# A change to a kernel

A Trainium2 kernel in raw Bass. Each change is traced through the code before it is run; then its result is given, and at the end why.

## The inputs

From the reference program:

~~~python
kernel_name = 'mk_conv_preact_d2_conv_nchw64_r2_238195'
~~~

The reference program's inputs, by name, type and shape:

~~~text
x: float32 [4, 32, 128, 128]
L0_conv_W_in: float32 [255, 32]
L0_conv_W_dw: float32 [85, 1, 3, 3]
L0_conv_fft_weight: float32 [85, 1, 1, 8, 5]
L0_conv_W_out: float32 [32, 85]
L1_conv_W_in: float32 [255, 32]
L1_conv_W_dw: float32 [85, 1, 3, 3]
L1_conv_fft_weight: float32 [85, 1, 1, 8, 5]
L1_conv_W_out: float32 [32, 85]
~~~

## The kernel

This version passes the check below. Parts that the changes do not touch are left out, as marked.

~~~python
from contextlib import ExitStack
import numpy as np
import concourse.bass as bass
import concourse.mybir as mybir
F32 = mybir.dt.float32
F16 = mybir.dt.float16
I32 = mybir.dt.int32
ALU = mybir.AluOpType
ACT = mybir.ActivationFunctionType
AX = mybir.AxisListType
LAYERS = 2
B, C, H, W = 4, 32, 128, 128
HID = 85
P = 8
Q = 4
BW = W // Q
TH, TW = 16, 8
PIX = TH * TW
STRIPS = BW // TW
TPS = H // TH
TPI = STRIPS * TPS
LT = B * TPI
TILES = LAYERS * LT
ALL = LAYERS * B * STRIPS
SC = (H + 2) * TW
SW = H * TW
IW = H * BW
GC = Q * HID
XS = 16.0
WS = 32.0
BS = 256.0
US = 1 / 128
SS = XS * WS
EPS = 1e-5
HI, LO = 0, 1
LEAD = 2
DRAIN = 3
# ... lines 38 to 43 stand in the diff
KH = P * (P // 2 + 1)
A, BB, T = range(3)
KINDS = 3
GROUPS = [((HI, 0, HI), (HI, 1, HI)),
          ((HI, 0, LO), (HI, 1, LO)),
          ((LO, 0, HI), (LO, 1, HI)),
          ((HI, -1, HI), (HI, -1, LO))]
PASSES = [(A, -1), (A, 0), (A, 1), (BB, -1), (BB, 0), (BB, 1), (T, -1)]
NPASS = len(PASSES)
# ... lines 53 to 60 left out
PIECES = ((0, 72), (72, H))
# ... lines 62 to 72 left out
def build(nc, x_in, edges_in, w_raw, w_fft, w_out, waves, squares, fold, sums, y_out):
    ctx = ExitStack()
    with ctx:
        def sb(name, shape, dt=F32):
            return ctx.enter_context(nc.sbuf_tensor(name, shape, dt))
        def sem(name):
            return ctx.enter_context(nc.semaphore(name))
        x = sb("x", [128, B, H, BW])
        edge1 = sb("edge1", [128, B, 2, H])
        out_edge = sb("out_edge", [128, H])
        xn = sb("xn", [128, H, TW + 2])
        parts = [sb(f"parts{i}", [128, 2, 3, SC], F16) for i in range(2)]
        stack = [sb(f"stack{i}", [128, KINDS, Q, SC], F16) for i in range(2)]
        yo = [sb(f"yo{i}", [128, SW]) for i in range(2)]
        edge = [yo[0][:, :].rearrange("p (b s h) -> p b s h", b=B, s=2), edge1]
        waves_sb = sb("waves", [128, 2, 128], F16)
        bas, inv = waves_sb[:, 0, :], waves_sb[:, 1, :]
        id16 = sb("id16", [128, 128], F16)
# ... lines 91 to 101 stand in the diff
        vl = sb("vl", [128, 9, HID], F16)
        wh = sb("wh", [128, 3 * HID], F16)
        wl = sb("wl", [128, 3 * HID], F16)
        amax = sb("amax", [128, LAYERS, 3])
        top = sb("top", [3, LAYERS])
        spread = sb("spread", [3, LAYERS, 3])
        tops = sb("tops", [128, LAYERS, 2])
        p2 = sb("p2", [128, LAYERS, 2])
        ip2 = sb("ip2", [128, LAYERS, 2])
# ... lines 111 to 117 stand in the diff
        gathered = sb("gathered", [128, Q, 2 * STRIPS * 6])
        apart = gathered
        inside = sb("inside", [128, 2])
        mv = sb("mv", [128, len(STATS), 2])
        ve = sb("ve", [128, 1])
        power = sb("power", [128, 1])
        nr = sb("nr", [128, 3])
        rstd = sb("rstd", [128, len(STATS)])
        rstd_edge = sb("rstd_edge", [128, len(STATS), 2])
        table = sb("table", [128, 1])
        xt = sb("xt", [128, PAIR, 2, 128], F16)
        xf = sb("xf", [128, 2, 2, GROUP * 128], F16)
        xs = sb("xs", [3 * C, HELD, Q, GROUP * 128], F16)
        g = sb("g", [128, 2, GC])
        y32 = sb("y32", [128, 2, GC])
        yh = sb("yh", [128, 2, GC], F16)
# ... lines 134 to 144 stand in the diff
        s_id = sem("s_id")
        s_waves = sem("s_waves")
# ... lines 147 to 152 stand in the diff
        s_x1 = sem("s_x1")
        s_rows = {strip: sem(f"s_rows{strip}") for strip in ROWS_BESIDE}
        s_edge_in = [sem(f"s_edge_in{i}") for i in range(2)]
        s_zero = sem("s_zero")
        s_amax = sem("s_amax")
        s_turned = sem("s_turned")
        s_spread = sem("s_spread")
        s_top = sem("s_top")
        s_fold = sem("s_fold")
# ... lines 162 to 189 left out
        s_stk = [[sem(f"s_stk_{kind}{i}") for kind in ("pairs", "thirds")] for i in range(2)]
        s_act_thirds = [sem(f"s_act_thirds{i}") for i in range(2)]
        s_first = [[[sem(f"s_first_{by}_{kind}_{i}") for kind in ("pairs", "thirds")] for by in ("sp", "pool", "act")]
                   for i in range(len(PIECES))]
        s_id16 = sem("s_id16")
        s_xt_made = sem("s_xt_made")
        s_xt = sem("s_xt")
        s_dft = sem("s_dft")
        s_xfh = sem("s_xfh")
# ... lines 199 to 204 stand in the diff
        s_yl = sem("s_yl")
        s_gate = sem("s_gate")
# ... lines 207 to 215 stand in the diff
        def need(eng, semaphore, value):
            if value > 0:
                eng.wait_ge(semaphore, value)
        def steps():
            return range(-LEAD, TILES + DRAIN)
        def live(i, offset):
            return 0 <= i + offset < TILES
        def layer(tile):
            return tile // LT
# ... lines 225 to 234 left out
        def load_pair(eng, strip, load, loaded, a=0, z=SC):
            k, q = load
            (part, dx, _), (part2, dx2, _) = GROUPS[k]
            src = parts[strip % 2][C * q:C * q + C, part, dx + 1:dx2 + 2, a:z]
            if dx2 == dx:
                src = src.broadcast_to([C, 2, z - a])
            eng.dma_start(stack[strip % 2][C * k:C * k + C, A:BB + 1, q, a:z], src).then_inc(loaded, 16)
        def load_third(eng, strip, load, loaded, a=0, z=SC):
            k, q = load
            z = min(z, SC - TW * k)
            eng.dma_start(stack[strip % 2][C * k:C * k + C, T, q, a:z],
                          parts[strip % 2][C * q:C * q + C, LO, 0, a + TW * k:z + TW * k]).then_inc(loaded, 16)
        def load_strip(eng, strip):
            need(eng, s_s, (strip - 1) * TPS)
# ... lines 249 to 270 left out
        def load_rows(sp, strip, n):
            if n in ROWS_BESIDE.get(strip, {}):
                b, part = ROWS_BESIDE[strip][n]
                rows = H // (2 * STRIPS)
                sp.dma_start(x[:, b, rows * part:rows * part + rows, :].rearrange("p r w -> p (r w)"),
                             x_in[:, b * IW + rows * BW * part:b * IW + rows * BW * (part + 1)]).then_inc(s_rows[strip], 16)
        def send(sp, e):
            l, b = STATS[e]
            sp.wait_ge(s_st, e + 1 - JOINED)
            sp.dma_start(sums[e], st[l][:, :, :].rearrange("p a b -> p (a b)")).then_inc(s_sent, 16)
        def gather(sp, e):
            sp.wait_ge(s_sent, 16 * (e + 1 - JOINED))
            sp.wait_ge(s_mv, e)
            for q in range(Q):
                sp.dma_start(gathered[C * q:C * q + C, :, :],
# ... lines 286 to 288 left out
        def load_piece(eng, piece, by):
            (hi, lo, thirds), loaded = FIRST_LOADS[piece][by], s_first[piece][by]
            first, last = PIECES[piece]
            a, z = (TW * (1 + first) if first else 0), (TW * (1 + last) if last < H else SC)
# ... lines 293 to 306 left out
            for load in thirds:
                load_third(eng, 0, load, loaded[1], a - 2 * TW if a else 0, z - 2 * TW if z < SC else SC)
# ... lines 309 to 314 left out
        def loads_at(h, q):
            return {2: (3, 4, 4, 5), 3: (6, 7, 7, 8)}[h][q] if h < 4 else GROUP * h - 7 + q
        turning = {turns_at(p): p for p in range(2, PAIRS)}
        transforming = {transforms_at(p): p for p in range(2, PAIRS)}
        leaving = {leaves_at(h): h for h in range(1, GROUPS_OF_TILES)}
        leaving_high = {leaves_at(h) - (1 if h >= 4 else 0): h for h in range(1, GROUPS_OF_TILES)}
# ... lines 321 to 333 left out
        def load_row(eng, h, q, k, loaded):
            need(eng, s_z, GROUP * (h - HELD + 1))
            eng.wait_ge((s_xfh, s_xfl)[SPECTRA[k]], h + 1)
            eng.dma_start(xs[C * k:C * k + C, h % HELD, q, :],
                          xf[C * q:C * q + C, h % 2, SPECTRA[k], :]).then_inc(loaded, 16)
        def load_spectrum(eng, h, q, loaded):
            for k in range(3):
                load_row(eng, h, q, k, loaded)
        def store(sp, strip):
            at = (strip - B * STRIPS) * SW
            sp.wait_ge(s_res, (strip + 1) * TPS // OUT)
            sp.dma_start(y_out[:, at:at + SW], yo[strip % 2][:, :]).then_inc(s_out[strip % 2], 16)
        @block.sync
        def _(sp):
            for k in range(STRIPS):
                rows = H // STRIPS
                sp.dma_start(x[:, 0, rows * k:rows * k + rows, :].rearrange("p r w -> p (r w)"),
                             x_in[:, rows * BW * k:rows * BW * (k + 1)]).then_inc(s_x0[k], 16)
            sp.dma_start(raw[0][:, :], w_raw[0]).then_inc(s_w[0], 16)
# ... lines 353 to 359 stand in the diff
            for piece in range(len(PIECES)):
                load_piece(sp, piece, 0)
            for q in (0, 1):
                load_spectrum(sp, 1, q, s_xs_first[1][0])
            for strip in range(1, ALL):
                load_strip(sp, strip)
                if strip == 1:
                    sp.dma_start(edge[0][:, 1:B, :, :], edges_in[:, 1:B, :, :]).then_inc(s_edge_in[1], 16)
                if strip >= B * STRIPS + 2:
                    store(sp, strip - 2)
            for strip in (ALL - 2, ALL - 1):
                store(sp, strip)
            for parity in s_out:
                sp.wait_ge(parity, 16 * B * STRIPS // 2)
        @block.tensor
        def _(pe):
            mm = nc.tensor.matmul
            pe.wait_ge(s_id, 16)
            def weights(l, turned, folded):
                pe.wait_ge(s_amax, l + 1)
                nc.tensor.transpose(turned, amax[:, l, :], id32).then_inc(s_turned, 1)
                if l == 0:
                    pe.wait_ge(s_fold_in, 16)
                mm(folded, fold_sb[:, :], fft[l][:, :], start=True, stop=True).then_inc(s_fold, 1)
            def spread_out(l, everywhere):
                pe.wait_ge(s_spread, l + 1)
                mm(everywhere, ones[:, :], spread[:, l, :], start=True, stop=True).then_inc(s_top, 1)
            def join(e):
                pe.wait_ge(s_apart, e + 1)
                mm(ps_o[:, 0:Q * 2 * STRIPS * 6], same, apart[:, :, :].rearrange("p q n -> p (q n)"),
                   start=True, stop=True).then_inc(s_joined, 1)
            join(0)
# ... lines 392 to 402 stand in the diff
                need(pe, s_xt, p if p != 1 else 0)
                bank = ps_s[1] if p == 1 else ps_xt
                for j in range(PAIR):
                    at = TW + PIX * ((PAIR * p + j) % TPS)
                    for part in (HI, LO):
                        col = 128 * (2 * j + part)
                        m = mm(bank[:, col:col + 128], parts[strip % 2][:, part, 1, at:at + PIX], id16[:, :],
                               start=True, stop=True)
                m.then_inc(s_xt_made, 1)
            def transform(p):
                pe.wait_ge(s_xt, p + 1)
                if p % 2 == 0:
                    need(pe, s_xfl, p // 2)
                turned_pixels = xts[1] if p == 1 else xt
                for j in range(PAIR):
                    out = ps_x[:, 128 * ((PAIR * p + j) % GROUP):128 * ((PAIR * p + j) % GROUP) + 128]
                    mm(out, turned_pixels[:, j, HI, :], bas, start=True, stop=False)
                    m = mm(out, turned_pixels[:, j, LO, :], bas, start=False, stop=True)
# ... lines 421 to 427 left out
            def pixels(kind, i, q, dy, rows=128):
                at = TW * (1 + TH * (i % TPS) + dy)
                return stack[(i // TPS) % 2][0:rows, kind, q, at:at + PIX]
            def conv(i, q):
                w = cw[layer(i)]
                for m, (kind, dy) in enumerate(PASSES):
                    rows = 3 * C if kind == T else 128
                    mm(ps_s[i % 2][:, HID * q:HID * (q + 1)], pixels(kind, i, q, dy, rows), w[0:rows, m, :],
                       start=(q == 0 and m == 0), stop=False)
            def gate(i, bands):
                for q in bands:
                    t = mm(ps_g[:, HID * q:HID * (q + 1)], pixels(A, i, q, 0), pw[layer(i)][:, 1, :],
                           start=(q == 0), stop=(q == Q - 1))
                return t
            def spectra_loaded(h):
                if h == 0:
                    for by in range(2):
                        pe.wait_ge(s_xs_first[0][by], 16 * len(FIRST_SPECTRA[by]))
                elif h == 1:
# ... lines 447 to 453 stand in the diff
                    for by, loads in enumerate(FIRST_LOADS[tile // (TPS // 2)]):
                        need(pe, s_first[tile // (TPS // 2)][by][kind], count(loads, kind))
                elif kind == 0:
                    strip_stacked(pe, strip)
            def begins(tile):
                return tile % TPS == 0 or tile == TPS // 2
            def conv_begins(i):
                if begins(i):
                    stacks_loaded(i, 0)
                    stacks_loaded(i, 1)
                if i % LT == 0:
                    pe.wait_ge(s_projection, PROJECTIONS * (layer(i) + 1))
                    pe.wait_ge(s_taps, TAPS * (layer(i) + 1))
            for i in steps():
                if i > 0 and live(i, 0):
# ... lines 469 to 482 stand in the diff
                if i == 8:
                    spread_out(1, everywhere[1])
                if i == 13:
                    pe.wait_ge(s_res, 2)
                    join(1)
                if live(i, -6) and i % OUT == 2:
                    tile = i - 6
                    k = tile % (2 * OUT)
                    if tile == OUT:
                        pe.wait_ge(s_weff, LAYERS)
                    if tile == 2 * OUT:
# ... lines 494 to 503 stand in the diff
                    if i > 0:
                        conv(i, 1)
                if i in turning and i >= 0:
                    turn(turning[i])
                if live(i, 0):
                    gate(i, range(Q // 2, Q)).then_inc(s_gate, 1)
                    conv(i, 2)
                    conv(i, 3)
                if live(i, 2):
                    if (i + 2) % LT == 0:
                        pe.wait_ge(s_projection, PROJECTIONS * (layer(i + 2) + 1))
                        pe.wait_ge(s_weff, layer(i + 2) + 1)
                    if (i + 2) % GROUP == 0:
                        spectra_loaded((i + 2) // GROUP)
                    need(pe, s_y, i + 2)
                    col = 128 * ((i + 2) % GROUP)
                    for q in range(Q):
                        z = mm(ps_z[:, HID * q:HID * (q + 1)], xs[:, (i + 2) // GROUP % HELD, q, col:col + 128],
                               pw[layer(i + 2)][0:3 * C, 0, :], start=(q == 0), stop=(q == Q - 1))
# ... lines 523 to 531 left out
                if live(i, 0):
                    s, k = ps_s[i % 2], i % 2
                    need(pe, s_yh, i + 1)
                    mm(s[:, 0:GC], inv, yh[:, k, :], start=False, stop=False)
                    need(pe, s_yl, i + 1)
                    mm(s[:, 0:GC], inv, yl[:, k, :], start=False, stop=True).then_inc(s_s, 1)
        @block.scalar
        def _(act):
# ... lines 540 to 542 left out
            def hi_of_projection(l):
                act.wait_ge(s_scaled, l + 1)
                need(act, s_projection, PROJECTIONS * l)
                need(act, s_wl, l)
                nc.scalar.activation(wh[:, :], win[l], ACT.Copy).then_inc(s_wh, 1)
            def hi_of_taps(l):
                act.wait_ge(s_merged, l + 1)
                need(act, s_taps, TAPS * l)
                need(act, s_vl, l)
                nc.scalar.activation(vh[:, :, :].rearrange("p t o -> p (t o)"), wdw[l], ACT.Copy).then_inc(s_vh, 1)
            def rows(group):
                return slice(C * group, C * group + C)
            def projection(l, k):
# ... lines 556 to 558 left out
                nc.scalar.activation(pw[l][rows(k), :, :], w[rows(k), HID:3 * HID].rearrange("p (a o) -> p a o", a=2),
                                     ACT.Copy).then_inc(s_projection, 1)
            def taps(l, kind, k):
# ... lines 562 to 564 left out
                nc.scalar.activation(cw[l][rows(k), 3 * kind:3 * kind + 3, :], (vh, vl)[part][rows(k), dx + 1::3, :],
                                     ACT.Copy).then_inc(s_taps, 1)
            def third(l, k):
                act.wait_ge(s_vh, l + 1)
                nc.scalar.activation(cw[l][rows(k), 6, :], vh[rows(k), 3 * k, :], ACT.Copy).then_inc(s_taps, 1)
# ... lines 570 to 576 left out
            def hi(strip, dx, rows):
                nc.scalar.activation(
                    parts[strip % 2][:, HI, 1 + dx, TW:TW + SW].rearrange("p (r w) -> p r w", w=TW)[:, rows],
                    xn[:, rows, 1 + dx:1 + dx + TW], ACT.Copy).then_inc(s_xh, 1)
            def hi_part(strip, dx):
# ... lines 582 to 585 left out
                hi(strip, dx, slice(0, H))
            act.wait_ge(s_table, 1)
            nc.scalar.activation(table[:, :], table[:, :], ACT.Gelu)
            act.wait_ge(s_zero, 4 + LAYERS)
            def turned_over(p):
                act.wait_ge(s_xt_made, p + 1)
                need(act, s_dft, p if p != 1 else 0)
                nc.scalar.activation((xts[1] if p == 1 else xt[:, :, :, :]).rearrange("p a b n -> p (a b n)"),
                                     (ps_s[1] if p == 1 else ps_xt)[:, :], ACT.Copy).then_inc(s_xt, 1)
            def hi_of_spectrum(h):
                act.wait_ge(s_dft, 2 * h + 2)
                if h in (2, 3):
# ... lines 598 to 604 stand in the diff
            hi(0, ORDER[1], slice(*PIECES[0]))
            turned_over(0)
            turned_over(1)
            hi_of_projection(0)
            hi_of_spectrum(0)
            hi(0, ORDER[2], slice(*PIECES[0]))
            act.wait_ge(s_xn, 4)
            hi(0, ORDER[0], slice(*PIECES[1]))
            hi_of_taps(0)
            for n in range(PROJECTIONS):
                placing(0, n)
            for n in (6, 11, 12, 13, 10):
                placing(0, n)
            load_piece(act, 0, 2)
            hi(0, ORDER[1], slice(*PIECES[1]))
            hi(0, ORDER[2], slice(*PIECES[1]))
# ... lines 621 to 634 stand in the diff
                    turned_over(turning[i])
                if live(i, 2):
                    need(act, s_y, i + 3)
                    need(act, s_s, i + 1)
                    nc.scalar.activation(yh[:, i % 2, :], y32[:, i % 2, :], ACT.Copy).then_inc(s_yh, 1)
                if i == -1:
                    turned_over(turning[i])
                if i < 0:
                    for dx in (ORDER[0:1], ORDER[1:])[i + LEAD]:
                        hi_part(1, dx)
                strip, mine = staged(i, {1: 1, 3: 3, 5: 5}, {2: 1, 3: 3, 5: 5})
# ... lines 646 to 651 stand in the diff
                    need(act, s_s, (strip - 1) * TPS)
                    for load in THIRDS_BY_ACT[i % TPS]:
                        load_third(act, strip, load, s_act_thirds[strip % 2])
                if i == 37:
                    hi_of_projection(1)
                if i == 46:
                    hi_of_taps(1)
                if 70 <= i <= 119 and i % TPS in (TPS - 2, TPS - 1):
                    placing(1, 2 * ((i + 2) // TPS - 9) + (i % TPS == TPS - 1))
        @block.gpsimd
        def _(pool):
# ... lines 663 to 668 left out
            def edge_out(b, side):
                strip = STRIPS * b + (STRIPS - 1) * side
                pool.wait_ge(s_res, (strip + 1) * TPS // OUT)
                need(pool, s_edge, 16 * (2 * b + side))
                nc.gpsimd.tensor_copy(out_edge[:, :], x[:, b, :, (BW - 1) * side]).then_inc(s_out_edge, 1)
            def edge_across(b, side):
                pool.wait_ge(s_out_edge, 2 * b + side + 1)
                if side:
                    dst, src = edge[1][C:128, b, 0, :], out_edge[0:128 - C, :]
                else:
                    pool.wait_ge(s_cleared, 1)
                    dst, src = edge[1][0:128 - C, b, 1, :], out_edge[C:128, :]
                pool.dma_start(dst, src).then_inc(s_edge, 16)
            root(0)
            for piece in range(len(PIECES)):
                load_piece(pool, piece, 1)
            for i in steps():
                if i == 0:
# ... lines 687 to 693 stand in the diff
                    k = i % 2
                    need(pool, s_s, i + 1)
                    need(pool, s_yh, i + 3)
                    nc.gpsimd.tensor_tensor(yl[:, k, :], y32[:, k, :], yh[:, k, :], ALU.subtract).then_inc(s_yl, 1)
                for e, at in AGGREGATING.items():
                    if i == at:
                        root(e)
                strip = (i - 4) // TPS - 1
                if 0 <= strip < B * STRIPS and strip % STRIPS in (0, STRIPS - 1):
# ... lines 703 to 707 left out
        @block.vector
        def _(dve):
            links = [0]
            v = nc.vector
            def link(ins):
                links[0] += 1
                ins.then_inc(s_chain, 1)
                dve.wait_ge(s_chain, links[0])
            def maxima(l):
                dve.wait_ge(s_w[l], 32)
                for k, (rows, w) in enumerate(((128, win[l]), (128, wdw[l]), (KH, fft[l][:, :]))):
                    last = v.tensor_reduce(amax[0:rows, l, k:k + 1], w, AX.X, ALU.max, apply_absolute_value=True)
                last.then_inc(s_amax, 1)
            def turned_maxima(l):
                dve.wait_ge(s_turned, l + 1)
                dve.wait_ge(s_fold, l + 1)
                link(v.tensor_reduce(top[:, l:l + 1], turned[l], AX.X, ALU.max))
                dve.wait_ge(s_id, 16)
                v.tensor_scalar(spread[:, l, :], squares_sb[0:3, 0, 0:3], top[:, l:l + 1], None, ALU.mult).then_inc(s_spread, 1)
            def scales(l):
                dve.wait_ge(s_top, l + 1)
                every = everywhere[l]
                v.tensor_scalar(tops[:, l, 0:1], every[:, 0:1], 1e-30, None, ALU.max)
                link(v.tensor_reduce(tops[:, l, 1:2], every[:, 1:3], AX.X, ALU.max))
                link(v.tensor_scalar(tops[:, l, 1:2], tops[:, l, 1:2], 1e-30, None, ALU.max))
                link(v.tensor_scalar(p2[:, l, :].bitcast(I32), tops[:, l, :].bitcast(I32), 0x7F800000, None,
# ... lines 734 to 740 stand in the diff
                taps = wdw[l].rearrange("p (t o) -> p t o", t=9)
                dve.wait_ge(s_scaled, l + 1)
                v.scalar_tensor_tensor(taps, taps, ip2[:, l, 1:2],
                                       win[l][:, None, 0:HID].broadcast_to([128, 9, HID]),
                                       ALU.mult, ALU.mult).then_inc(s_merged, 1)
            def lo_of_projection(l):
                dve.wait_ge(s_wh, l + 1)
                need(dve, s_projection, PROJECTIONS * l)
                v.tensor_tensor(wl[:, :], win[l], wh[:, :], ALU.subtract).then_inc(s_wl, 1)
            def lo_of_taps(l):
                dve.wait_ge(s_vh, l + 1)
                need(dve, s_taps, TAPS * l)
                v.tensor_tensor(vl[:, :, :], wdw[l].rearrange("p (t o) -> p t o", t=9), vh[:, :, :],
                                ALU.subtract).then_inc(s_vl, 1)
            def spectrum(l):
                dve.wait_ge(s_fold, l + 1)
                v.tensor_scalar(weff[l][:, :], folded[l], ip2[:, l, 1:2], 1.0 / (BS * BS * US),
                                ALU.mult, ALU.mult).then_inc(s_weff, 1)
            def first_taps():
                dve.wait_ge(s_vl, 1)
                for part, groups in ((vh, slice(0, 3 * C)), (vl, slice(C, 2 * C))):
                    last = v.tensor_copy(cw[0][groups, 0:6, :].rearrange("p (k t) o -> p k t o", k=2),
                                         part[groups, :, :].rearrange("p (t d) o -> p d t o", d=3)[:, 1:3, :, :])
                    if part is vh:
                        link(last)
                last.then_inc(s_taps, 6)
            def image_stats(b, n):
                rows = H // (2 * STRIPS)
                if b == 0:
                    dve.wait_ge(s_x0[n // 2], 16)
                elif b == 1:
                    need(dve, s_x1, 16 if n == 0 else 0)
# ... lines 773 to 781 left out
                last = v.bn_stats(st[0][:, n, :], x[:, b, rows * n:rows * n + rows, :].rearrange("p r w -> p (r w)"))
                if n == 2 * STRIPS - 1:
                    if b < JOINED:
                        link(last)
                    else:
                        last.then_inc(s_st, 1)
            def part_bands(b):
                need(dve, s_joined, b)
                v.tensor_tensor(apart[:, :, :],
                                st[0][:, :, :].rearrange("p a b -> p (a b)")[:, None, :].broadcast_to([128, Q, 2 * STRIPS * 6]),
                                own[:, :, None].broadcast_to([128, Q, 2 * STRIPS * 6]), ALU.mult).then_inc(s_apart, 1)
            def half_stats(strip, h):
# ... lines 794 to 797 left out
                last = v.bn_stats(st[1][:, 2 * k + h, :], x[:, b, row:row + H // 2, TW * k:TW * k + TW])
                if h == 1 and k == STRIPS - 1:
                    last.then_inc(s_st, 1)
            def aggregate(e):
                if e < JOINED:
                    dve.wait_ge(s_joined, e + 1)
                    v.bn_aggr(mv[:, e, :], ps_o[:, 0:Q * 2 * STRIPS * 6]).then_inc(s_mv, 1)
# ... lines 805 to 807 left out
            def variance(e):
                dve.wait_ge(s_mv, e + 1)
                v.tensor_scalar(ve[:, :], mv[:, e, 1:2], EPS, None, ALU.add).then_inc(s_var, 1)
            def refine(e):
                dve.wait_ge(s_root, e + 1)
                v.tensor_scalar(nr[:, 1:2], nr[:, 0:1], nr[:, 0:1], ve[:, 0:1], ALU.mult, ALU.mult).then_inc(s_nr1, 1)
            def refine_more(e):
                dve.wait_ge(s_nr1, e + 1)
                v.tensor_scalar(nr[:, 2:3], nr[:, 1:2], -0.5, 1.5, ALU.mult, ALU.add).then_inc(s_nr2, 1)
            def inverse_root(e):
                dve.wait_ge(s_nr2, e + 1)
                v.tensor_scalar(rstd[:, e:e + 1], nr[:, 2:3], nr[:, 0:1], XS, ALU.mult, ALU.mult).then_inc(s_rstd, 1)
            def edge_root(e):
                dve.wait_ge(s_rstd, e + 1)
                v.tensor_scalar(rstd_edge[:, e, :], inside[:, :], rstd[:, e:e + 1], None, ALU.mult).then_inc(s_norm, 1)
            NORMALIZING = [(aggregate, variance), (refine, refine_more), (inverse_root, edge_root)]
            def normalize(strip, rows):
                l, b, k = place(strip)
                e = STATS.index((l, b))
                left, right = (1 if k == 0 else 0), TW + (1 if k == STRIPS - 1 else 2)
                v.tensor_scalar(xn[:, rows, left:right], x[:, b, rows, TW * k + left - 1:TW * k + right - 1],
                                mv[:, e, 0:1], rstd[:, e:e + 1], ALU.subtract, ALU.mult).then_inc(s_xn, 1)
                if k in (0, STRIPS - 1):
# ... lines 831 to 835 left out
                    v.tensor_scalar(xn[:, rows, (TW + 1) * side], edge[l][:, b, side, rows],
                                    mv[:, e, 0:1], rstd_edge[:, e, side:side + 1],
                                    ALU.subtract, ALU.mult).then_inc(s_xn, 1)
            def norm(strip):
# ... lines 840 to 842 left out
                normalize(strip, slice(0, H))
            def norm_piece(piece):
                dve.wait_ge(s_norm, 1)
                normalize(0, slice(*PIECES[piece]))
            def lo(strip, dx, rows):
                part = parts[strip % 2][:, :, 1 + dx, TW:TW + SW].rearrange("p a (r w) -> p a r w", w=TW)
                v.tensor_tensor(part[:, LO, rows], xn[:, rows, 1 + dx:1 + dx + TW], part[:, HI, rows],
                                ALU.subtract).then_inc(s_xl, 1)
            def lo_part(strip, dx):
                dve.wait_ge(s_xn, norms(strip))
                dve.wait_ge(s_xh, splits(strip, ORDER.index(dx)))
                lo(strip, dx, slice(0, H))
            def lo_piece(piece, *shifts):
                dve.wait_ge(s_xn, 2 * piece + 2)
                for dx in shifts:
                    dve.wait_ge(s_xh, len(ORDER) * piece + ORDER.index(dx) + 1)
                    lo(0, dx, slice(*PIECES[piece]))
            def lo_of_spectrum(h):
                dve.wait_ge(s_xfh, h + 1)
                v.scalar_tensor_tensor(xf[:, h % 2, 1, :], ps_x[:, :], US, xf[:, h % 2, 0, :],
# ... lines 863 to 868 stand in the diff
                v.memset(parts[i][:, :, :, SC - TW:SC], 0.0).then_inc(s_zero, 1)
            for l in range(LAYERS):
                v.memset(pw[l][:, :, :], 0.0).then_inc(s_zero, 1)
            link(v.memset(inside[:, :], 1.0))
            v.memset(inside[0:C, 0:1], 0.0)
            v.memset(inside[128 - C:128, 1:2], 0.0)
            link(v.memset(own[:, :], 0.0))
            for q in range(Q):
                last = v.memset(own[C * q:C * q + C, q:q + 1], 1.0)
            link(last)
            dve.wait_ge(s_id, 16)
            v.tensor_copy(id16[:, :], id32).then_inc(s_id16, 1)
# ... lines 881 to 899 left out
            lo_of_spectrum(0)
            lo_piece(0, ORDER[2])
            lo_piece(1, ORDER[0])
            spectrum(0)
            lo_of_taps(0)
            first_taps()
            for i in steps():
                if live(i, -1):
# ... lines 908 to 914 stand in the diff
                    strip, mine = staged(i, {0: 0, 2: 2, 4: 4, 6: 6}, {1: 0, 3: 2, 4: 4, 6: 6})
                    for part in mine:
                        if part == 0:
                            if strip != STRIPS:
                                norm(strip)
                        else:
                            lo_part(strip, ORDER[part // 2 - 1])
                if i == 0:
                    lo_part(1, ORDER[2])
                if i >= 0:
                    split_beside()
                if i == (STRIPS - 2) * TPS:
                    norm(STRIPS)
                if live(i, 2):
                    k = i % 2
                    need(dve, s_z, i + 3)
                    need(dve, s_yl, i + 1)
                    v.tensor_tensor(y32[:, k, :].rearrange("p (q o) -> p q o", q=Q),
# ... lines 933 to 938 stand in the diff
                    row = TH * (tile % TPS)
                    need(dve, s_o, tile // OUT + 1)
                    if l == LAYERS - 1 and tile % TPS == 0:
# ... lines 942 to 950 stand in the diff
                if i == -2:
                    lo_piece(1, *ORDER[1:])
                    norm(1)
                if i == -1:
                    lo_part(1, ORDER[0])
                    lo_part(1, ORDER[1])
                if i == 2:
                    maxima(1)
# ... lines 959 to 975 left out
def fourier():
    yy, xx = np.meshgrid(np.arange(P), np.arange(P), indexing="ij")
    values, heights, sources, seen = [], [], [], set()
    for kh in range(P):
        for kw in range(P // 2 + 1):
# ... lines 981 to 984 left out
            theta = 2 * np.pi * (kh * yy + kw * xx) / P
            src = [(kh, kw), mirror] if kw in (0, P // 2) else [(kh, kw)]
            if mirror == (kh, kw):
                values.append(np.cos(theta))
                heights.append(1 / P)
                sources.append(src[:1])
            else:
                for wave in (np.cos(theta), np.sin(theta)):
                    values.append(wave)
                    heights.append(np.sqrt(2) / P)
                    sources.append(src)
    assert len(values) == P * P
    return [v.reshape(-1) for v in values], heights, sources
def constants():
    values, heights, sources = fourier()
    full = np.zeros((2, PIX, PIX))
    fold = np.zeros((KH, 128))
    for n, (wave, height, src) in enumerate(zip(values, heights, sources)):
        size = np.abs(wave)
        if ((size > 0.1) & (size < 0.9)).any():
            scales = ((1393 / 32, 985 / 32), (1970 / 32, 1393 / 32))
        else:
            scales = ((float(np.float16(BS * height)), 0.0),) * 2
        for way, (one, root) in enumerate(scales):
            held = np.sign(wave) * np.where(size > 0.9, one, np.where(size > 0.1, root, 0.0))
            for half in range(2):
                for p in range(P * P):
                    full[way, (half * P + p // P) * TW + p % P, half * P * P + n] = held[p]
        for kh, kw in src:
            fold[kh * (P // 2 + 1) + kw, [n, P * P + n]] += (BS * height) ** 2 / (scales[0][0] * scales[1][0]) / len(src)
    assert (full == full.astype(np.float16)).all()
    return {"waves": np.stack([full[0], full[1].T], 1).astype(np.float16),
            "squares": np.stack([np.eye(128), np.tile(np.eye(C), (Q, Q))], 1).astype(np.float32),
            "fold": fold.astype(np.float32)}
def kernel(**inputs):
    import concourse.bacc as bacc
    from concourse.bass_utils import run_bass_kernel_spmd
    x = np.asarray(inputs["x"]).reshape(B, C, H, Q, BW).transpose(3, 1, 0, 2, 4)
    edges = np.zeros((Q, C, B, 2, H), x.dtype)
    edges[1:, :, :, 0] = x[:-1, ..., -1]
    edges[:-1, :, :, 1] = x[1:, ..., 0]
    arrays = {"x": np.ascontiguousarray(x).reshape(Q * C, B * IW), "edges": edges.reshape(Q * C, B, 2, H)}
    for l in range(LAYERS):
        raw = {k: np.asarray(inputs[f"L{l}_conv_{k}"]) for k in ("W_in", "W_dw", "fft_weight", "W_out")}
        w_in = np.tile(raw["W_in"].T, (Q, 1))
# ... lines 1030 to 1036 stand in the diff
          for k, a in arrays.items()}
    y = nc.dram_tensor("out_y", (Q * C, B * IW), F32, kind="ExternalOutput").ap()
    sums = [nc.dram_tensor(f"sums{e}", (128, 2 * STRIPS * 6), F32, kind="Internal").ap() for e in range(len(STATS))]
    per_layer = [[ap[f"{k}{l}"] for l in range(LAYERS)] for k in ("w_raw", "w_fft", "w_out")]
    build(nc, ap["x"], ap["edges"], *per_layer, ap["waves"], ap["squares"], ap["fold"], sums, y)
    got = run_bass_kernel_spmd(nc, [{"in_" + k: a for k, a in arrays.items()}], core_ids=[0])
    y = got.results[0]["out_y"].reshape(Q, C, B, STRIPS, H, TW)
    return np.ascontiguousarray(y.transpose(2, 1, 4, 0, 3, 5)).reshape(B, C, H, W)
~~~

## The check

Each version is built for the chip and then run in the instruction-level simulator with its race detector on. The run must end, and the outputs must be finite and agree with the reference within bounds. A version can fail by a data race, a semaphore race, a deadlock, NaN or inf, wrong values, a read of memory that it has not written, or a refusal by the build. The simulator fills memory that was never written with NaN and refuses most reads of bytes that still belong to an earlier tile.

## Change 1, to the kernel above

~~~diff
--- before.py
+++ after.py
@@ -38,6 +38,8 @@
 WARM = (2, 20)
 OUT = 4
 PAIR, GROUP = 2, 4
+BLOCK = 32
+BLOCKS = -(-HID // BLOCK)
 HELD = 3
 PAIRS, GROUPS_OF_TILES = TILES // PAIR, TILES // GROUP
 SPECTRA = (0, 0, 1)
@@ -91,11 +93,11 @@
         squares_sb = sb("squares_sb", [128, 2, 128])
         id32, same = squares_sb[:, 0, :], squares_sb[:, 1, :]
         own = sb("own", [128, Q])
-        turned_results = sb("turned_results", [128, 2 * OUT * Q * 128])
+        turned_results = sb("turned_results", [128, 2 * OUT * Q * BLOCKS * BLOCK])
         raw = [turned_results[:, 0:12 * HID], yo[1][:, 0:12 * HID]]
-        last = turned_results[0:KH, (2 * OUT - 1) * Q * 128:]
+        last = turned_results[0:KH, (2 * OUT - 1) * Q * BLOCKS * BLOCK:]
         fold_sb, fft = last[:, 0:128], [last[:, 128 + HID * i:128 + HID * (i + 1)] for i in range(LAYERS)]
-        ones = turned_results[0:3, (2 * OUT - 1) * Q * 128 + 384:2 * OUT * Q * 128]
+        ones = sb("ones", [3, 128])
         win = [r[:, 0:3 * HID] for r in raw]
         wdw = [r[:, 3 * HID:] for r in raw]
         vh = sb("vh", [128, 9, HID], F16)
@@ -111,7 +113,7 @@
         cw = [sb(f"cw{i}", [128, NPASS, HID], F16) for i in range(LAYERS)]
         pw = [sb(f"pw{i}", [128, 2, HID], F16) for i in range(LAYERS)]
         weff = [sb(f"weff{i}", [128, HID]) for i in range(LAYERS)]
-        wo = [sb(f"wo{i}", [HID, C]) for i in range(LAYERS)]
+        wo = [sb(f"wo{i}", [128, BLOCKS, C]) for i in range(LAYERS)]
         gsc = [sb(f"gsc{i}", [128, 1]) for i in range(LAYERS)]
         osc = [sb(f"osc{i}", [128, 1]) for i in range(LAYERS)]
         st = [sb(f"st{i}", [128, 2 * STRIPS, 6]) for i in range(LAYERS)]
@@ -134,11 +136,14 @@
         yl = sb("yl", [128, 2, GC], F16)
         xts = [xt, yh[:, :, :].rearrange("p k o -> p (k o)")[:, 0:PAIR * 2 * 128].rearrange(
             "p (a b n) -> p a b n", a=PAIR, b=2)]
-        ft = turned_results[0:HID, :].rearrange("p (t q n) -> p t q n", q=Q, n=128)
+        f = sb("f", [128, 2, Q, BLOCKS * BLOCK])
+        ft = turned_results[:, :].rearrange("p (t q b n) -> p t q b n", q=Q, b=BLOCKS, n=BLOCK)
         def bank(name):
             return ctx.enter_context(nc.psum_tensor(name, [128, 512], F32))
         ps_s = [bank("ps_s0"), bank("ps_s1")]
-        ps_xt, ps_x, ps_g, ps_z, ps_ft, ps_o = (bank(n) for n in ("ps_xt", "ps_x", "ps_g", "ps_z", "ps_ft", "ps_o"))
+        ps_xt, ps_x, ps_g, ps_z = (bank(n) for n in ("ps_xt", "ps_x", "ps_g", "ps_z"))
+        ps_os = [bank("ps_o0"), bank("ps_o1")]
+        ps_o = ps_os[0]
         turned = [ps_g[0:3, 0:128], ps_o[0:3, 0:128]]
         folded = [ps_z[:, 8:8 + HID], ps_o[:, 128:128 + HID]]
         everywhere = [ps_z[:, 0:3], ps_o[:, 256:259]]
@@ -147,6 +152,7 @@
         s_fold_in = sem("s_fold_in")
         s_w = [sem(f"s_w{i}") for i in range(LAYERS)]
         s_wo = sem("s_wo")
+        s_wo_scaled = sem("s_wo_scaled")
         s_x0 = [sem(f"s_x0_{i}") for i in range(STRIPS)]
         s_apart = sem("s_apart")
         s_joined = sem("s_joined")
@@ -199,6 +205,7 @@
         s_xfl = sem("s_xfl")
         s_xs_first = [[sem(f"s_xs_first_{by}_{h}") for by in ("sp", "pool")] for h in range(2)]
         s_xs = [sem(f"s_xs{i}") for i in range(HELD)]
+        s_xs_act = [sem(f"s_xs_act{i}") for i in range(HELD)]
         s_z = sem("s_z")
         s_y = sem("s_y")
         s_yh = sem("s_yh")
@@ -207,9 +214,9 @@
         s_gelu = sem("s_gelu")
         s_s = sem("s_s")
         s_f = sem("s_f")
-        s_ftp = sem("s_ftp")
         s_ft = sem("s_ft")
         s_o = sem("s_o")
+        s_o_half = sem("s_o_half")
         s_res = sem("s_res")
         s_out = [sem(f"s_out{i}") for i in range(2)]
         block = ctx.enter_context(nc.Block())
@@ -353,7 +360,7 @@
             sp.dma_start(edge[0][:, 0, :, :], edges_in[:, 0, :, :]).then_inc(s_edge_in[0], 16)
             sp.dma_start(waves_sb[:, :, :], waves).then_inc(s_waves, 16)
             for l in range(LAYERS):
-                sp.dma_start(wo[l][:, :], w_out[l]).then_inc(s_wo, 16)
+                sp.dma_start(wo[l][:, :, :], w_out[l]).then_inc(s_wo, 16)
             sp.dma_start(raw[1][:, :], w_raw[1]).then_inc(s_w[1], 16)
             sp.dma_start(fft[1][:, :], w_fft[1]).then_inc(s_w[1], 16)
             sp.dma_start(x[:, 1, :, :].rearrange("p r w -> p (r w)"), x_in[:, IW:2 * IW]).then_inc(s_x1, 16)
@@ -392,11 +399,10 @@
             weights(0, turned[0], folded[0])
             spread_out(0, everywhere[0])
             pe.wait_ge(s_waves, 16)
-            pe.wait_ge(s_wo, 16 * LAYERS)
             pe.wait_ge(s_id16, 1)
             def warm(n):
                 for _ in range(n):
-                    mm(ps_ft[:, 0:256], bas, waves_sb[:, :, :].rearrange("p a n -> p (a n)"), start=True, stop=True)
+                    mm(ps_os[1][:, 0:256], bas, waves_sb[:, :, :].rearrange("p a n -> p (a n)"), start=True, stop=True)
             def turn(p):
                 strip = PAIR * p // TPS
                 pe.wait_ge(s_xl, (1 if p < 2 else 1 + len(ORDER)) if strip == 0 else splits(strip, 0))
@@ -447,7 +453,8 @@
                     for by in range(2):
                         pe.wait_ge(s_xs_first[1][by], 16 * 2 * 3)
                 else:
-                    pe.wait_ge(s_xs[h % HELD], 16 * 3 * Q * ((h - 2) // HELD + 1))
+                    pe.wait_ge(s_xs[h % HELD], 16 * 3 * (Q - 1) * ((h - 2) // HELD + 1))
+                    pe.wait_ge(s_xs_act[h % HELD], 16 * 3 * ((h - 2) // HELD + 1))
             def stacks_loaded(tile, kind):
                 strip = tile // TPS
                 if strip == 0:
@@ -469,14 +476,6 @@
                     need(pe, s_f, i - 1)
                     conv_begins(i)
                     conv(i, 0)
-                if live(i, -2):
-                    k = i % 2
-                    need(pe, s_f, i - 1)
-                    need(pe, s_ft, i - 2)
-                    for q in range(Q):
-                        t = nc.tensor.transpose(ps_ft[0:HID, q * 128:(q + 1) * 128],
-                                                g[:, k, HID * q:HID * (q + 1)], id32)
-                    t.then_inc(s_ftp, 1)
                 if i == 7:
                     pe.wait_ge(s_res, 1)
                     weights(1, turned[1], folded[1])
@@ -494,10 +493,20 @@
                         pe.wait_ge(s_mv, JOINED)
                     need(pe, s_ft, tile + OUT)
                     need(pe, s_res, tile // OUT)
-                    for q in range(Q):
-                        o = mm(ps_o[C * q:C * q + C, :], wo[layer(tile)][:, :], ft[:, k:k + OUT, q, :],
-                               start=True, stop=True)
-                    o.then_inc(s_o, 1)
+                    if tile % LT == 0:
+                        pe.wait_ge(s_wo_scaled, layer(tile) + 1)
+                    for n in range(2):
+                        if n == 1:
+                            pe.wait_ge(s_o_half, tile // OUT + 1)
+                        for block in range(BLOCKS):
+                            for half in range(2):
+                                rows = slice(BLOCK * (2 * half + n), BLOCK * (2 * half + n + 1))
+                                out = ps_os[half][:, 0:OUT * 2 * BLOCK].rearrange("p (t n x) -> p t n x", n=2, x=BLOCK)
+                                for q in range(Q):
+                                    o = mm(out[C * q:C * q + C, :, n, :], wo[layer(tile)][rows, block, :],
+                                           ft[rows, k:k + OUT, q, block, :],
+                                           start=(block == 0), stop=(block == BLOCKS - 1))
+                        o.then_inc((s_o_half, s_o)[n], 1)
                 if live(i, 0):
                     need(pe, s_gelu, i)
                     gate(i, range(Q // 2))
@@ -598,7 +607,8 @@
                     for by in range(2):
                         act.wait_ge(s_xs_first[h - 2][by], 16 * (len(FIRST_SPECTRA[by]) if h == 2 else 2 * 3))
                 elif h > 3:
-                    act.wait_ge(s_xs[(h - 2) % HELD], 16 * 3 * Q * ((h - 4) // HELD + 1))
+                    act.wait_ge(s_xs[(h - 2) % HELD], 16 * 3 * (Q - 1) * ((h - 4) // HELD + 1))
+                    act.wait_ge(s_xs_act[(h - 2) % HELD], 16 * 3 * ((h - 4) // HELD + 1))
                 nc.scalar.activation(xf[:, h % 2, 0, :], ps_x[:, :], ACT.Copy, scale=US).then_inc(s_xfh, 1)
             act.wait_ge(s_xn, 2)
             hi(0, ORDER[0], slice(*PIECES[0]))
@@ -621,14 +631,9 @@
             for i in steps():
                 if i in leaving_high:
                     hi_of_spectrum(leaving_high[i])
-                if live(i, -2):
-                    need(act, s_ftp, i - 1)
-                    need(act, s_o, (i - 2 - 2 * OUT) // OUT + 1)
-                    nc.scalar.activation(ft[:, (i - 2) % (2 * OUT), :, :].rearrange("p q n -> p (q n)"), ps_ft[0:HID, 0:Q * 128],
-                                         ACT.Copy).then_inc(s_ft, 1)
                 if live(i, 0):
                     need(act, s_gate, i + 1)
-                    need(act, s_ftp, i - 1)
+                    need(act, s_f, i - 1)
                     nc.scalar.activation(g[:, i % 2, :], ps_g[:, 0:GC], ACT.Gelu,
                                          scale=gsc[layer(i)][:, 0:1]).then_inc(s_gelu, 1)
                 if i in turning and i != -1:
@@ -646,6 +651,9 @@
                 if i >= 0:
                     for part in mine:
                         hi_part(strip, ORDER[part // 2])
+                for h in range(2, GROUPS_OF_TILES):
+                    if loads_at(h, Q - 1) == i:
+                        load_spectrum(act, h, Q - 1, s_xs_act[h % HELD])
                 strip = i // TPS + 1
                 if i >= 0 and i % TPS in THIRDS_BY_ACT and strip < ALL:
                     act.wait_ge(s_xl, splits(strip, ORDER.index(-1)))
@@ -687,7 +695,7 @@
                     for q in (2, 3):
                         load_spectrum(pool, 1, q, s_xs_first[1][1])
                 for h in range((i + 4) // GROUP, (i + 7) // GROUP + 1):
-                    for q in range(Q):
+                    for q in range(Q - 1):
                         if 2 <= h < GROUPS_OF_TILES and loads_at(h, q) == i:
                             load_spectrum(pool, h, q, s_xs[h % HELD])
                 if live(i, 2):
@@ -734,7 +742,10 @@
                                      ALU.bitwise_and))
                 link(v.reciprocal(ip2[:, l, :], p2[:, l, :]))
                 v.tensor_scalar(gsc[l][:, :], p2[:, l, 0:1], 1.0 / SS, None, ALU.mult)
-                v.tensor_scalar(osc[l][:, :], p2[:, l, 0:1], p2[:, l, 1:2], 1.0 / SS, ALU.mult, ALU.mult)
+                link(v.tensor_scalar(osc[l][:, :], p2[:, l, 0:1], p2[:, l, 1:2], 1.0 / SS, ALU.mult, ALU.mult))
+                dve.wait_ge(s_wo, 16 * LAYERS)
+                v.tensor_scalar(wo[l][:, :, :].rearrange("p b c -> p (b c)"), wo[l][:, :, :].rearrange("p b c -> p (b c)"),
+                                osc[l][:, 0:1], None, ALU.mult).then_inc(s_wo_scaled, 1)
             def scale(l):
                 v.tensor_scalar(win[l], win[l], ip2[:, l, 0:1], WS, ALU.mult, ALU.mult).then_inc(s_scaled, 1)
             def merge(l):
@@ -863,6 +874,7 @@
                                        ALU.mult, ALU.subtract).then_inc(s_xfl, 1)
             v.memset(table[:, :], 0.0).then_inc(s_table, 1)
             v.memset(ones[:, :], 1.0)
+            v.memset(f[:, :, :, HID:], 0.0)
             link(v.memset(amax[:, :, :], 0.0))
             for i in range(2):
                 v.memset(parts[i][:, :, :, 0:TW], 0.0).then_inc(s_zero, 1)
@@ -908,7 +920,8 @@
                     k = (i - 1) % 2
                     need(dve, s_s, i)
                     need(dve, s_gelu, i)
-                    v.tensor_tensor(g[:, k, :], ps_s[k][:, 0:GC], g[:, k, :], ALU.mult).then_inc(s_f, 1)
+                    v.tensor_tensor(f[:, k, :, 0:HID], ps_s[k][:, 0:GC].rearrange("p (q o) -> p q o", q=Q),
+                                    g[:, k, :].rearrange("p (q o) -> p q o", q=Q), ALU.mult).then_inc(s_f, 1)
                 if i in leaving:
                     lo_of_spectrum(leaving[i])
                 def split_beside():
@@ -933,6 +946,11 @@
                                     ps_z[:, 0:GC].rearrange("p (q o) -> p q o", q=Q),
                                     weff[layer(i + 2)][:, None, :].broadcast_to([128, Q, HID]),
                                     ALU.mult).then_inc(s_y, 1)
+                if live(i, -1):
+                    dve.wait_ge(s_f, i)
+                    need(dve, s_o, (i - 1 - 2 * OUT) // OUT + 1)
+                    v.transpose(ft[:, (i - 1) % (2 * OUT), :, :, :].rearrange("p q b n -> p (q b n)"),
+                                f[:, (i - 1) % 2, :, :].rearrange("p q h -> p (q h)")).then_inc(s_ft, 1)
                 if live(i, -6) and i % OUT == 2:
                     tile = i - 6
                     l, b, k = place(tile // TPS)
@@ -942,9 +960,12 @@
                         need(dve, s_out[k % 2], 16 * ((tile // TPS - B * STRIPS) // 2))
                     xv = x[:, b, row:row + OUT * TH, TW * k:TW * k + TW]
                     staging = yo[k % 2][:, TW * row:TW * (row + OUT * TH)].rearrange("p (r w) -> p r w", w=TW)
-                    v.scalar_tensor_tensor(xv if l + 1 < LAYERS else staging,
-                                           ps_o[:, :].rearrange("p (r w) -> p r w", w=TW),
-                                           osc[l][:, 0:1], xv, ALU.mult, ALU.add).then_inc(s_res, 1)
+                    for half in range(2):
+                        old, new = (r.rearrange("p (t s r) w -> p t s r w", t=OUT, s=2)[:, :, half, :, :]
+                                    for r in (xv, xv if l + 1 < LAYERS else staging))
+                        o = v.tensor_tensor(new, ps_os[half][:, 0:OUT * 2 * BLOCK].rearrange(
+                            "p (t r w) -> p t r w", t=OUT, w=TW), old, ALU.add)
+                    o.then_inc(s_res, 1)
                     if l + 1 < LAYERS:
                         dve.wait_ge(s_res, tile // OUT + 1)
                         half_stats(tile // TPS, tile % TPS // OUT)
@@ -1030,7 +1051,9 @@
         w_dw = np.broadcast_to(raw["W_dw"].reshape(HID, 9).T.reshape(9 * HID), (Q * C, 9 * HID))
         arrays[f"w_raw{l}"] = np.ascontiguousarray(np.concatenate([w_in, w_dw], 1))
         arrays[f"w_fft{l}"] = np.ascontiguousarray(raw["fft_weight"].reshape(HID, -1).T)
-        arrays[f"w_out{l}"] = np.ascontiguousarray(raw["W_out"].T)
+        w_out = np.zeros((BLOCKS * BLOCK, C), np.float32)
+        w_out[0:HID] = raw["W_out"].T
+        arrays[f"w_out{l}"] = np.ascontiguousarray(np.tile(w_out.reshape(BLOCKS, BLOCK, C).transpose(1, 0, 2), (128 // BLOCK, 1, 1)))
     arrays.update(constants())
     nc = bacc.Bacc("TRN2", target_bir_lowering=False, num_devices=1)
     ap = {k: nc.dram_tensor("in_" + k, a.shape, mybir.dt.from_np(a.dtype), kind="ExternalInput").ap()
~~~

### Trace

1. Hunks in order.
- `BLOCK = 32`, `BLOCKS = 3`.
- `turned_results` shrinks to 3072 columns; `last` starts at 2688; `ones` becomes its own tensor.
- `wo[l]` becomes [128, 3, 32].
- New `f` [128, 2, 4, 96]; `ft` is now `p t q b n`; bank `ps_ft` gives way to `ps_os[1]`; `ps_o = ps_os[0]`.
- Semaphores: `s_wo_scaled`, `s_xs_act`, `s_o_half` added, `s_ftp` removed.
- SP: load of `wo` in the new shape.
- PE: `s_wo` wait dropped; `warm` writes `ps_os[1]`; `s_xs` count split 144/48; transposes removed with their waits on `s_f`, `s_ft`; output projection rebuilt from 32-row matmuls.
- ACT: split `s_xs` waits; copy into `ft` removed with waits on `s_ftp`, `s_o`; Gelu waits `s_f`; band 3 spectrum loads added.
- Pool: bands 0..2 only.
- DVE: `wo` scaled by `osc`; memset of the padding of `f`; product into `f`; `v.transpose` into `ft`; residual add from two banks.
- Host: `w_out` padded to 96 rows and tiled four times.

2. Space and aliases. PSUM: two `ps_s`, four named banks, two `ps_os` make 8. SBUF: `turned_results` gives back 4096 bytes, `f` takes 3072, `ones` 512, `wo` 2×256 more: 4096 in, 4096 out. `last` has 384 columns and needs 128+170 = 298. `raw[0]` covers columns 0..1019, now slots 0, 1, 2 (384 each); slot 7 holds `fold_sb`, `fft`.

3. Does the transpose overwrite those aliases too early? Tile 0 is transposed at DVE step 1, after `lo_of_taps(0)` and `first_taps()` on DVE, and after `s_s >= 1`, which follows PE's `conv_begins(0)` waits on `s_projection`, `s_taps`, which follow ACT's reads of `win[0]`, `wdw[0]`. Slot 7 is written at step 8 after `s_s >= 8` (PE's end of step 7, later than `weights(1, ...)` in that step); `maxima(1)` reads `fft[1]` at DVE step 2 and PE waited on `s_amax`. Both aliases are released in time.

4. Values. The Trainium skill (VectorE: DVE Perf Modes) states the DVE transpose works on 32×32 blocks. So `ft[32g+j, t, q, b, n]` = `f[32g+n, q, 32b+j]`. Row group g = 2·half+n holds pixels 32g..32g+31, tile rows 4g..4g+3. Bank `half`, column (t, n, x) equals (t, r = 4n + x//8, w); the DVE view `(t s r)` with s = half gives row 16t+8·half+r, which agrees. Host `wo[32g+j, b]` = row 32b+j, zero beyond 85; `f[..., 85:96]` is memset to 0 before linked instructions. Scaling `wo` by `osc` replaces the old multiply.

5. Written-bits. The Trainium skill (PSUM — Partial Sum Buffer) says `first_mm` clears bits for bank × written quadrants. Per (half, q) the output is quadrant q of bank `half`; n = 0 runs blocks 0..2 to the end, then n = 1 starts, clears bits, leaves n = 0 data and writes other columns. No two open groups share bank × quadrant. Row tiles: n = 0 puts rows 0 in bank 0, rows 64 in bank 1; n = 1 puts rows 32 and 96 there, behind `pe.wait_ge(s_o_half, tile // OUT + 1)`: 1 at tile 0, 64 at tile 252, one increment per group, attached to the last matmul; matmuls complete in program order. The next group's n = 0 waits `s_res >= tile // OUT`, which follows `s_o`. Operands start at 0/32/64/96, both on the same rows, fp32 as before.

6. `ps_os[1]` and warm-ups. `warm` writes it with a 128-row matmul; the call sites are left out. Its first DVE read waits `s_o >= 1`, incremented by a later matmul. `s_res` sits on the half 1 add only; the DVE queue is strict FIFO and both adds read different banks and write different rows, so it covers half 0. `join(1)` and `weights(1)` still wait `s_res` 2 and 1.

7. `wo`. `scales(l)` links `osc`, waits `s_wo >= 32` (both loads, the full count), increments `s_wo_scaled`; PE waits 1 at tile 0 (step 6), 2 at tile 128 (step 134). SP issues both loads before any of its printed waits. `scales(1)` is called in left-out lines after `s_top >= 2` from PE step 8, far before 134.

8. `ft` handover. DVE step i transposes tile i−1, count `s_ft` = i. PE step 6 needs 4 (DVE step 4), step 258 needs 256 (DVE step 256, `live(256,-1)` true). DVE step 4 needs `s_z >= 7` from PE step 4, `s_s >= 4`: no cycle. Slot reuse: step 9 (tile 8, slot 0) needs `s_o >= 1`, PE step 6; step 13 needs 2, PE step 10; step 256 needs 62. Each covers the readers of that slot.

9. `f` and `g`. The transpose reads `f[k]` after `dve.wait_ge(s_f, i)`. The product at step i+2 rewrites `f[k]`: is it ordered behind that read? No wait on `s_ft` stands on DVE. Directly it is same-queue FIFO, write after read. Through other engines: product at step i+2 waits `s_s >= i+2`, PE step i+1, which waits `s_yl >= i+2` (tile i+1, made at step i−1): before the transpose, so no chain in general. On steps with i % 4 = 2 in layer 0 `s_res` waits intervene. The Trainium skill (VectorE: DVE Perf Modes) warns of read-after-write on one engine only; here the product of step i+1 and the awaited `s_f >= i+1` lie between: that wait shows a later DVE instruction complete, and the transpose of step i precedes it in the FIFO. That line closes it. Gelu at step i overwrites `g[i%2]`, last read by the product for tile i−2, count i−1: `need(act, s_f, i - 1)` matches. `ps_s` reuse keeps `need(pe, s_f, i - 1)`.

10. Spectrum loads by ACT. `loads_at(h, 3)`: 5, 8, then 4h−4 (12, ..., 248 for h = 63). Counts: Pool 9 DMAs = 144, ACT 3 = 48 per use. The waits `s_z >= 4(h−2)` order reuse of the semaphore after PE's wait; h = 4: `s_z >= 8` from PE step 5. ACT also waits `s_xfh`, `s_xfl >= h+1`; Pool formerly issued the same load at the same step with these waits. `leaves_at` is left out. Since Pool loads band 0 at 4h−7 behind `s_xfl >= h+1` and DVE's step i+… needs Pool's `s_yl`, `lo_of_spectrum(h)` lies near or before 4h−7, three steps ahead of ACT's wait. PE needs the load at step 4h−2, ACT's step 4h−4 needs `s_gate`, `s_s >= 4h−3`, both earlier. ACT's own wait in `hi_of_spectrum(h+2)` comes after its load.

11. Weighing. No fault certain on any schedule shows in the printed lines. The riskiest new access is the row-tile pair in one bank, closed by the `s_o_half` wait; next the rewrite of `f`, closed by `dve.wait_ge(s_f, i)`. Remaining exposure is a refusal of the strided 32-row matmuls or of the transpose. The forecast is a pass.

Verdict before the run: it passes the check (chance of passing: 72 in 100).

### Result

The version passed the check.

## Why change 1 passed

A near version failed with a data race:

~~~text
PsumBankConflict: PSUM bank conflict (core 0): PE WRITE(ps_o0) and the earlier PE WRITE(ps_o0) both use PSUM bank 6, partitions 0-31, and nothing orders them: the earlier instruction is PE instruction #362 and engine PE is only synchronized with PE instructions through #292. PSUM collision: two Tensor Engine matmuls from different row tiles (stationary operands at SBUF partitions 0 and 32, tiling mode 32x32) write the same PSUM bank quadrant (partitions 0-31 and 0-31) without ordering. The PE array runs different row tiles of one tiling mode concurrently; on trn2 this is NRT error 1004 (PSUM_COLLISION) at 4 or more fp32 columns per matmul and silently wrong sums at 1-2 columns.
[cut]
~~~

From that version to this one:

~~~diff
--- before.py
+++ after.py
@@ -217,4 +217,5 @@
         s_ft = sem("s_ft")
         s_o = sem("s_o")
+        s_o_half = sem("s_o_half")
         s_res = sem("s_res")
         s_out = [sem(f"s_out{i}") for i in range(2)]
@@ -496,4 +497,6 @@
                         pe.wait_ge(s_wo_scaled, layer(tile) + 1)
                     for n in range(2):
+                        if n == 1:
+                            pe.wait_ge(s_o_half, tile // OUT + 1)
                         for block in range(BLOCKS):
                             for half in range(2):
@@ -504,5 +507,5 @@
                                            ft[rows, k:k + OUT, q, block, :],
                                            start=(block == 0), stop=(block == BLOCKS - 1))
-                    o.then_inc(s_o, 1)
+                        o.then_inc((s_o_half, s_o)[n], 1)
                 if live(i, 0):
                     need(pe, s_gelu, i)
~~~

The riskiest place is the new output projection, where 32-row matmuls from different row tiles share a bank. With `rows = slice(BLOCK * (2 * half + n), ...)`, bank `ps_os[0]` is written from SBUF partitions 0 (n = 0) and 32 (n = 1), `ps_os[1]` from 64 and 96, each over the same quadrants `C * q:C * q + C`, though in disjoint columns. The rule is in the Trainium skill (PSUM — Partial Sum Buffer): different row tiles of one tiling mode may not write one bank × quadrant at the same time, and software must order them; program order on PE does not. The message agrees.

`pe.wait_ge(s_o_half, tile // OUT + 1)` keeps it right. The increment rides on the last n = 0 matmul, and matmuls complete in program order, so all 24 are done before n = 1 starts. The reverse handover, n = 1 to the next group's n = 0, is closed by `need(pe, s_res, tile // OUT)`, which follows `s_o`.

The near version had no `s_o_half`, only `o.then_inc(s_o, 1)` after both n. Its message names two PE writes of `ps_o0`, partitions 0-31, stationary operands at partitions 0 and 32: that is half = 0, q = 0, n = 0 against n = 1. The pass comes from the simulator; the chip was not run.

The trace in hindsight. Step 5 decided it: it paired rows 0/32 and 64/96 per bank and closed them with the `s_o_half` wait, counts 1 and 64 correct.

No printed line makes a step false. Step 9's "tile i+1, made at step i−1" holds: PE step i+1 has `need(pe, s_yl, i + 1)` for its own tile, value i+2, and Pool makes it at step i−1.

Resting on left-out lines: step 3 (the printed call of `conv_begins` stands under `i > 0`, so the one for tile 0 is not shown), step 6 (`warm` call sites), step 7 (`scales(1)` placement), step 10 (`leaves_at`, "near or before 4h−7" is a guess). The result settles, in the simulator, that the build accepts the strided matmuls and `v.transpose`, that ACT's loads do not deadlock, and that the rewrite of `f` raises no race.

To carry over. When a matmul is split into 32-row tiles whose outputs share a PSUM bank, list the stationary start partition of each write per bank × quadrant, and look for a completion-semaphore wait or an explicit drain on PE wherever that partition changes, including from one group to the next.
